# Filler matmuls that keep the PE array clocked up during the lead-in of the attention row-max pipeline

A Trainium2 kernel in raw Bass, reviewed for correctness before it was run.

## The reference

~~~python
import numpy as np
import jax
import jax.numpy as jnp
def _softmax(x, axis=-1):
    return jax.nn.softmax(x, axis=axis)
def _gelu(x):
    return jax.nn.gelu(x, approximate=True)
def _silu(x):
    return jax.nn.silu(x)
def _sigmoid(x):
    return jax.nn.sigmoid(x)
def _layernorm(x, axis=-1, eps=1e-05):
    m = jnp.mean(x, axis=axis, keepdims=True)
    v = jnp.var(x, axis=axis, keepdims=True)
    return (x - m) / jnp.sqrt(v + eps)
def _scatter_add(tgt, idx, src, axis=0):
    return tgt.at[idx].add(src)
def _segment_sum(src, seg, n):
    return jax.ops.segment_sum(src, seg, n)
kernel_name = 'mk_adaln_d1_jaxref_r8_90346e'
def setup_inputs(seed: int=0):
    np.random.seed(seed)
    _w = jnp.asarray
    def _L0_attn_setup():
        import jax, jax.numpy as jnp
        import numpy as np
        HIDDEN = 256
        N_HEADS = 16
        N_KV_HEADS = 4
        HEAD_DIM = HIDDEN // N_HEADS
        ROPE_THETA = 10000.0
        B, S = (1, 256)
        def _apply_rope(x, position_ids, theta=ROPE_THETA):
            b, s, h, hd = x.shape
            dim_half = hd // 2
            inv_freq = 1.0 / theta ** (jnp.arange(0, dim_half, 2, dtype=jnp.float32) / dim_half)
            freqs = position_ids[:, :, None].astype(jnp.float32) * inv_freq[None, None, :]
            cos = jnp.cos(freqs)[:, :, None, :]
            sin = jnp.sin(freqs)[:, :, None, :]
            x_rot = x[..., :dim_half].reshape(b, s, h, dim_half // 2, 2)
            x0, x1 = (x_rot[..., 0], x_rot[..., 1])
            rotated = jnp.stack([x0 * cos - x1 * sin, x0 * sin + x1 * cos], axis=-1)
            rotated = rotated.reshape(b, s, h, dim_half)
            return jnp.concatenate([rotated, x[..., dim_half:]], axis=-1)
        key = jax.random.key(seed)
        k0, k1, k2, k3, k4 = jax.random.split(key, 5)
        std = 0.02
        return {'hidden_states': jax.random.normal(k0, (B, S, HIDDEN), dtype=jnp.float32), 'Wq': jax.random.normal(k1, (HIDDEN, N_HEADS * HEAD_DIM), dtype=jnp.float32) * std, 'Wk': jax.random.normal(k2, (HIDDEN, N_KV_HEADS * HEAD_DIM), dtype=jnp.float32) * std, 'Wv': jax.random.normal(k3, (HIDDEN, N_KV_HEADS * HEAD_DIM), dtype=jnp.float32) * std, 'Wo': jax.random.normal(k4, (HIDDEN, HIDDEN), dtype=jnp.float32) * std}
    _L0_attn_in = _L0_attn_setup()
    def _L0_ffn_setup():
        import jax, jax.numpy as jnp
        import numpy as np
        TOP_K = 4
        key = jax.random.key(seed)
        ks = jax.random.split(key, 8)
        B, S, H = (1, 128, 256)
        E, I = (60, 176)
        I_SH = 704
        s = 0.02
        return {'hidden_states': jax.random.normal(ks[0], (B, S, H), jnp.float32), 'gate_w': jax.random.normal(ks[1], (E, H), jnp.float32) * s, 'shared_gate_w': jax.random.normal(ks[2], (1, H), jnp.float32) * s, 'w13': jax.random.normal(ks[3], (E, 2 * I, H), jnp.float32) * s, 'w2': jax.random.normal(ks[4], (E, H, I), jnp.float32) * s, 'se_gate_up_w': jax.random.normal(ks[5], (2 * I_SH, H), jnp.float32) * s, 'se_down_w': jax.random.normal(ks[6], (H, I_SH), jnp.float32) * s}
    _L0_ffn_in = _L0_ffn_setup()
    _L0_c = _w((lambda *s: np.random.randn(*s).astype(np.float32) * 0.05)(1, 256))
    _L0_wmod = _w((lambda *s: np.random.randn(*s).astype(np.float32) * 0.05)(256, 6 * 256) * 256 ** (-0.5))
    _d = {'L0_attn_hidden_states': _L0_attn_in['hidden_states'], 'L0_attn_Wq': _L0_attn_in['Wq'], 'L0_attn_Wk': _L0_attn_in['Wk'], 'L0_attn_Wv': _L0_attn_in['Wv'], 'L0_attn_Wo': _L0_attn_in['Wo'], 'L0_ffn_gate_w': _L0_ffn_in['gate_w'], 'L0_ffn_shared_gate_w': _L0_ffn_in['shared_gate_w'], 'L0_ffn_w13': _L0_ffn_in['w13'], 'L0_ffn_w2': _L0_ffn_in['w2'], 'L0_ffn_se_gate_up_w': _L0_ffn_in['se_gate_up_w'], 'L0_ffn_se_down_w': _L0_ffn_in['se_down_w'], 'L0_c': _L0_c, 'L0_wmod': _L0_wmod}
    _x0 = _d['L0_attn_hidden_states']
    _d['L0_attn_hidden_states'] = jax.random.normal(jax.random.fold_in(jax.random.key(seed), 1), (1, 1024, 256), dtype=_x0.dtype)
    del _x0
    return _d
def reference(L0_attn_hidden_states, L0_attn_Wq, L0_attn_Wk, L0_attn_Wv, L0_attn_Wo, L0_ffn_gate_w, L0_ffn_shared_gate_w, L0_ffn_w13, L0_ffn_w2, L0_ffn_se_gate_up_w, L0_ffn_se_down_w, L0_c, L0_wmod):
    def _L0_attn_ref(hidden_states, Wq, Wk, Wv, Wo):
        import jax, jax.numpy as jnp
        import numpy as np
        HIDDEN = 256
        N_HEADS = 16
        N_KV_HEADS = 4
        HEAD_DIM = HIDDEN // N_HEADS
        ROPE_THETA = 10000.0
        B, S = (1, 256)
        def _apply_rope(x, position_ids, theta=ROPE_THETA):
            b, s, h, hd = x.shape
            dim_half = hd // 2
            inv_freq = 1.0 / theta ** (jnp.arange(0, dim_half, 2, dtype=jnp.float32) / dim_half)
            freqs = position_ids[:, :, None].astype(jnp.float32) * inv_freq[None, None, :]
            cos = jnp.cos(freqs)[:, :, None, :]
            sin = jnp.sin(freqs)[:, :, None, :]
            x_rot = x[..., :dim_half].reshape(b, s, h, dim_half // 2, 2)
            x0, x1 = (x_rot[..., 0], x_rot[..., 1])
            rotated = jnp.stack([x0 * cos - x1 * sin, x0 * sin + x1 * cos], axis=-1)
            rotated = rotated.reshape(b, s, h, dim_half)
            return jnp.concatenate([rotated, x[..., dim_half:]], axis=-1)
        b, s, _ = hidden_states.shape
        groups = N_HEADS // N_KV_HEADS
        q = (hidden_states @ Wq).reshape(b, s, N_HEADS, HEAD_DIM)
        k = (hidden_states @ Wk).reshape(b, s, N_KV_HEADS, HEAD_DIM)
        v = (hidden_states @ Wv).reshape(b, s, N_KV_HEADS, HEAD_DIM)
        position_ids = jnp.broadcast_to(jnp.arange(s)[None, :], (b, s))
        q = _apply_rope(q, position_ids)
        k = _apply_rope(k, position_ids)
        if groups > 1:
            k = jnp.repeat(k, groups, axis=2)
            v = jnp.repeat(v, groups, axis=2)
        scale = 1.0 / jnp.sqrt(jnp.float32(HEAD_DIM))
        scores = jnp.einsum('bshd,bthd->bhst', q, k) * scale
        attn = jax.nn.softmax(scores, axis=-1)
        out = jnp.einsum('bhst,bthd->bshd', attn, v)
        out = out.reshape(b, s, HIDDEN)
        return out @ Wo
    def _L0_ffn_ref(hidden_states, gate_w, shared_gate_w, w13, w2, se_gate_up_w, se_down_w):
        import jax, jax.numpy as jnp
        import numpy as np
        TOP_K = 4
        orig_shape = hidden_states.shape
        E, H = gate_w.shape
        I = w2.shape[2]
        x = hidden_states.reshape(-1, H)
        M = x.shape[0]
        gu = x @ se_gate_up_w.T
        I_sh = se_down_w.shape[1]
        shared = jax.nn.silu(gu[:, :I_sh]) * gu[:, I_sh:] @ se_down_w.T
        shared = shared * jax.nn.sigmoid(x @ shared_gate_w.T)
        logits = x @ gate_w.T
        probs = jax.nn.softmax(logits.astype(jnp.float32), axis=-1)
        weights, sel = jax.lax.top_k(probs, TOP_K)
        cw = jnp.zeros((M, E), jnp.float32).at[jnp.arange(M)[:, None], sel].add(weights)
        def step(acc, ews):
            w13_e, w2_e, cw_e = ews
            gu_e = x @ w13_e.T
            h = jax.nn.silu(gu_e[:, :I]) * gu_e[:, I:]
            return (acc + cw_e[:, None] * (h @ w2_e.T), None)
        sparse, _ = jax.lax.scan(step, jnp.zeros((M, H), jnp.float32), (w13, w2, cw.T))
        return (shared + sparse).reshape(orig_shape)
    x = L0_attn_hidden_states
    mod = (_silu(L0_c) @ L0_wmod).reshape(L0_c.shape[0], 6, 1, -1)
    sa, ca, ga, sb, cb, gb = (mod[:, 0], mod[:, 1], mod[:, 2], mod[:, 3], mod[:, 4], mod[:, 5])
    ga = (2 * (ga >= 0) - 1) * jnp.maximum(jnp.abs(ga), 0.25)
    gb = (2 * (gb >= 0) - 1) * jnp.maximum(jnp.abs(gb), 0.25)
    h = _layernorm(x, axis=-1) * (1 + ca) + sa
    x = x + ga * _L0_attn_ref(h, L0_attn_Wq, L0_attn_Wk, L0_attn_Wv, L0_attn_Wo)
    h = _layernorm(x, axis=-1) * (1 + cb) + sb
    x = x + gb * _L0_ffn_ref(h, L0_ffn_gate_w, L0_ffn_shared_gate_w, L0_ffn_w13, L0_ffn_w2, L0_ffn_se_gate_up_w, L0_ffn_se_down_w)
    return x
_drawn_inputs = setup_inputs
def setup_inputs(seed=0):
    import zlib
    import numpy as np
    out = dict(_drawn_inputs(seed))
    spreads = {}
    factors = {'L0_attn_Wq': 8.0,
     'L0_attn_Wk': 8.0,
     'L0_attn_Wv': 8.0,
     'L0_attn_Wo': 8.0,
     'L0_ffn_gate_w': 8.0,
     'L0_ffn_shared_gate_w': 8.0,
     'L0_ffn_w13': 8.0,
     'L0_ffn_w2': 8.0,
     'L0_ffn_se_gate_up_w': 8.0,
     'L0_ffn_se_down_w': 8.0,
     'L0_c': 8.0,
     'L0_wmod': 8.0}
    for name, (base, spread) in spreads.items():
        noise = np.random.default_rng([zlib.crc32(name.encode()), seed]).standard_normal(out[name].shape)
        drawn = base * np.exp(spread * noise) if base else spread * noise
        out[name] = jnp.asarray(drawn.astype(out[name].dtype))
    for name, factor in factors.items():
        out[name] = (out[name] * factor).astype(out[name].dtype)
    return out
~~~

## The kernel before

This version passed the check below.

Parts that the change does not touch are left out, as marked.

~~~python
import concourse.bass as bass
from concourse import mybir
from contextlib import ExitStack
FULL = 30
def blocks_of(full, experts):
    halves = (experts - full) // 2
    pairs = (full + halves) // 2
    blocks, one, two = [], 0, full
    for q in range(pairs):
        blocks.append([one])
        one += 1
        if (q + 1) * halves // pairs > q * halves // pairs:
            blocks.append([two, two + 1])
            two += 2
        else:
            blocks.append([one])
            one += 1
    return blocks + [[r] for r in range(one, full)]
def adaln_layer(nc, x_in, cos_in, sin_in, c_in, wmod_in, wqkv_in, wo_in, wr_in, segu_in, sedn_in,
                w_in, plan_in, h2rows, ychoice, out):
    f32, bf16, i32, u32 = mybir.dt.float32, mybir.dt.bfloat16, mybir.dt.int32, mybir.dt.uint32
    ALU, ACT, AX = mybir.AluOpType, mybir.ActivationFunctionType, mybir.AxisListType
    S, D = x_in.shape
    P = 128
    NT, NC = S // P, D // P
    HD, NH, NG = 16, 16, 4
    HP = 32
    AR = 4 * HD
    BM = 2 * HD
    BR = BM + 2
    NP = NH // 2
    QKV = (NH + 2 * NG) * HD
    NE, TOPK = 60, 4
    I = (w_in.shape[2] - D - D // 2) // (2 * NC)
    I13 = 2 * I
    OWN = 112
    REST = I - OWN
    OWN_AT = (0, I + REST)
    HALF = P // 2
    W_OWN, W_REST = NC * I13, NC * I13 + D
    WL = W_REST + D // 2
    ISH = segu_in.shape[1] // 2
    SHH = ISH // 2
    NSC = (ISH + P - 1) // P
    SLAST = ISH - (NSC - 1) * P
    MAXOV = 33
    HOLDS = blocks_of(FULL, NE)
    SPARE = len(HOLDS)
    NBLK = SPARE + 1
    LOADS = [r for held in HOLDS for r in held]
    BLOCK_OF = [b for b, held in enumerate(HOLDS) for r in held]
    EPS = 1e-5
    RING = 10
    BUFS = RING
    XBUFS, FIRST = 2 * RING, RING
    U = 2 * NG
    LEAD = NT + 2
    STEPS = U * NT
    Q_FILL, O_FILL = [4 * NT + 5], []
    fills = 4 * LEAD + 1
    for n in range(STEPS):
        half = 2 * (n + LEAD < STEPS)
        fills += half
        if n % NT == 1 and n > NT:
# ... lines 65 to 70 left out
    EARLY = NT - 3
    WARM = 16
    AT_BANK, WO_BANK, H2_BANK, LG_BANK, LAST_BANK = (5, 7, 5, 4), (5, 7, 5, 4), (4, 5, 5, 4), (7, 6), 4
    NB = SPARE + MAXOV
    LATE = SPARE % BUFS
    LATE_X = SPARE % XBUFS
    NBP = -(-NB // BUFS) * BUFS
    BY_ACT = (2, 3, 4, 5)
    LAST_OUT = (0, 1, 2, 3, 4, 5, 6, 7)
    ctx = ExitStack()
    with ctx:
        def sb(name, shape, dt=f32):
            return ctx.enter_context(nc.sbuf_tensor(name, shape, dt))
        def ps(name, shape):
            return ctx.enter_context(nc.psum_tensor(name, shape, f32))
        def sem(name):
            return ctx.enter_context(nc.semaphore(name))
# ... lines 88 to 91 left out
        QS = sb("QS", [P, 3 * 4 * 512 * 2], bf16)
        QT = sb("QT", [P, NP, S], bf16)
        QSB = sb("QSB", [P, NT, NH, AR], bf16)
        QTB = sb("QTB", [P, 2, 2, 512], bf16)
        KT = sb("KT", [P, NG, S], bf16)
        negm = sb("negm", [P, 2, 4, 4])
        SC = sb("SC", [P, 2048])
        VA = sb("VA", [P, NT, NG, HP])
        QSA = QS[:, 0:NT * NH * BM].rearrange("p (t h c) -> p t h c", t=NT, h=NH)
        QSf = QS[:, :].bitcast(f32)
        PT = [QSf[:, 2048 * b:2048 * b + 2048].rearrange("p (j q) -> p j q", j=4) for b in range(3)]
        OT = sb("OT", [P, 512])
        MOD = sb("MOD", [P, 2, D])
# ... lines 105 to 145 left out
        KSA = SC[:, :].bitcast(bf16)[:, 0:NT * NG * 3 * HD].rearrange("p (t g c) -> p t g c", t=NT, g=NG)
        KSB = QS[:, NT * NH * AR:NT * NH * AR + NT * NG * AR].rearrange("p (t g c) -> p t g c", t=NT, g=NG)
# ... lines 148 to 157 left out
        AT = qkv[:, :, :].rearrange("p t n -> p (t n)")[:, 0:NT * D].rearrange("p (t n) -> p t n", t=NT)
        KTB = xh[:, :, :].rearrange("p t n -> p (t n)").bitcast(bf16).rearrange("p (g s) -> p g s", g=NG)
# ... lines 160 to 163 left out
        PR = QSBf[:, 0:2 * TOPK * NE].rearrange("p (b k e) -> p b k e", b=2, k=TOPK)
# ... lines 165 to 175 left out
        XG = carve(P, D, RING) + [qkvf[:, D * b:D * b + D] for b in range(XBUFS - RING)]
        XGT = carve(P, D, 2)
        YS = carve(P, D, 4) + [xhf[:, D * b:D * b + D] for b in range(BUFS - 4)]
        HS, HST = carve(P, 2 * I, 2), carve(P, 4 * P, 2)
        SL = [OT[:, I * b:I * b + I] for b in range(2)]
# ... lines 181 to 193 left out
        YG = [ringf[:, TOPK * D * t:TOPK * D * (t + 1)].rearrange("p (k n) -> p k n", k=TOPK) for t in range(NT)]
        EP = [ps(f"EP{p}", [P, 2, 512]) for p in range(2)]
        M2 = ps("M2", [P, 2, 512])
        PM = ps("PM", [P, 2, 512])
        BANK = [EP[0][:, 0], EP[0][:, 1], EP[1][:, 0], EP[1][:, 1], M2[:, 0], M2[:, 1], PM[:, 0], PM[:, 1]]
        PV = BANK[6]
        YP = [PM[:, :, P * i:P * i + P] for i in range(2)]
        MR = [BANK[4], BANK[5], BANK[7]]
# ... lines 202 to 211 left out
        s_kb, s_qb, s_neg, s_negh, s_div, s_rsum, s_minus1 = (sem(n) for n in ("s_kb", "s_qb", "s_neg", "s_negh", "s_div", "s_rsum", "s_minus1"))
        s_qk, s_qkA, s_turn, s_k1, s_ropes = (sem(n) for n in ("s_qk", "s_qkA", "s_turn", "s_k1", "s_ropes"))
        s_k0 = sem("s_k0")
        m_fill, m_free, a_free, s_negm = sem("m_fill"), sem("m_free"), sem("a_free"), sem("s_negm")
# ... lines 216 to 228 left out
        QK = [(0, "K", 0, 0), (0, "Q", 0, 0), (0, "Q", 0, 2), (0, "K", 0, 2), (0, "Q", 0, 4), (0, "Q", 0, 6),
              (1, "K", 0, 0), (1, "K", 0, 2), (0, "K", 1, 0), (0, "K", 1, 2), (1, "K", 1, 0), (1, "K", 1, 2),
              (1, "Q", 0, 0), (1, "Q", 0, 2), (1, "Q", 0, 4), (1, "Q", 0, 6)]
        QK_COUNT, MOD_AT = (6, 6, 8, 8, 10, 12, 13, 15, 16, 16), (1, 1, 2, 3, 4, 4, 5, 6)
# ... lines 233 to 237 left out
        HALVES = [slice(NT // 2 * h, NT // 2 * (h + 1)) for h in range(2)]
# ... lines 239 to 244 left out
        def rope_parts(tt, lo=0, hi=NH + NG):
# ... lines 246 to 248 left out
            R = [rt[h][:, k, tt.start - 4 * h:tt.stop - 4 * h].rearrange("p t (h i) -> p t h i", i=4)[:, :, lo:hi] for k in range(4)]
# ... lines 250 to 461 left out
        def _(act):
# ... lines 463 to 474 left out
            def qk(n):
                act.wait_ge(s_qk, n + 1)
                dst, src = qk_evac(QK[n], BANK[n % 4])
                nc.scalar.activation(dst, src, ACT.Copy).then_inc(s_qkA, 1)
            rows_T1(0)
            rows_T1(1)
# ... lines 481 to 627 left out
        def _(dve):
# ... lines 629 to 712 left out
            def take_output():
# ... lines 714 to 717 left out
                nc.vector.tensor_tensor(AT[:, 4 * qh:4 * qh + 4, 4 * HD * g:4 * HD * (g + 1)].rearrange("p t (j d) -> p t j d", j=4),
                                        o[:, :, :, 0:HD], rsum[:, 0].unsqueeze(3).to_broadcast([P, 4, 4, HD]), ALU.mult).then_inc(m_free, 1)
            for k in range(LEAD):
                row_max(k, (2, 3))
                row_max(k, (0, 1))
                if k == NT:
                    ring[0] += 1
            for n in range(STEPS):
                k = n + LEAD
                if k < STEPS:
                    row_max(k, (2, 3))
# ... lines 729 to 921 left out
            def hidden_T(p1, b, experts=2):
                dve.wait_ge(m_ht, p1)
                H = BANK[4 + b]
# ... lines 925 to 984 left out
                return nc.vector.tensor_tensor(x[:, both, :], x[:, both, :], YG2[:, both, 0, :], ALU.add)
            def last_shared_out(t, ends):
                dve.wait_ge(s_dn, t + 1)
                ins = nc.vector.scalar_tensor_tensor(out=x[:, t, :], in0=BANK[6 + t % 2][:, 0:D], scalar=sgate[:, 0, t:t + 1],
                                                     in1=x[:, t, :], op0=ALU.mult, op1=ALU.add)
                ins.then_inc(s_fin if ends else s_sh, 1)
            shared_mul(5)
            dve.wait_ge(s_weight, NT)
            combine((0, 1), (0, 1))
            shared_mul(6)
            add_up(2).then_inc(s_fin, 2)
            shared_out(5)
            shared_mul(7)
            add_up(4).then_inc(s_fin, 2)
            combine((6, 7), ())
            last_shared_out(6, True)
            last_shared_out(7, True)
        @block.tensor
        def _(pe):
            mm, tr = nc.tensor.matmul, nc.tensor.transpose
            I_ = ident[:, :]
            def transpose_tiles(src, bank, tp):
                for t in range(2):
                    for c in range(NC):
                        o = (t * NC + c) * P
                        ins = tr(bank[:, o:o + P], src[:, 2 * tp + t, c * P:(c + 1) * P], I_)
                return ins
            def mod_columns(k, bank, parts=((0, 0), (0, 1), (1, 0), (1, 1))):
                for m, d in parts:
                    for c in range(NC):
                        o = (k + m) * D + d * P
                        at = (2 * (k > 0) + m) * NC + d
                        ins = mm(bank[:, at:at + 1], wmod[:, c, o:o + P], ccol[:, 3, c:c + 1], start=c == 0, stop=c == NC - 1)
                return ins
            pe.wait_ge(s_const, 2)
            for n in range(WARM):
                mm(BANK[7].rearrange("p (a n) -> p a n", a=4), onesb[:, :], onesb[:, :].unsqueeze(1).to_broadcast([P, 4, P]), start=True, stop=True)
            pe.wait_ge(s_crep, 1)
            pe.wait_ge(ld_mod[0], 16)
            def keep_busy(n, bank=BANK[7]):
                for _ in range(n):
                    mm(bank[:, P:4 * P].rearrange("p (a n) -> p a n", a=3), onesb[:, :], onesb[:, :].unsqueeze(1).to_broadcast([P, 3, P]), start=True, stop=True)
            for m in range(2):
                for d in range(NC):
                    ins = mod_columns(0, BANK[0], ((m, d),))
                    if (m, d) != (1, NC - 1):
                        keep_busy(1)
            ins.then_inc(s_mod, 1)
            keep_busy(4)
            pe.wait_ge(s_ident, 2)
            def rows_T1(tp):
                pe.wait_ge(s_h, tp + 1)
                transpose_tiles(xh, BANK[3 + tp], tp).then_inc(s_tr, 1)
            rows_T1(0)
            rows_T1(1)
            keep_busy(3)
            pe.wait_ge(ld_qkv, 16)
            pe.wait_ge(s_modc, 1)
            def later_mod(i):
                if i == 0:
                    pe.wait_ge(ld_mod[1], 16)
                    pe.wait_ge(s_qkvev, NT)
                if i == 4:
                    pe.wait_ge(s_modev, 1)
                if i < 4:
                    b, c = divmod(i, NC)
                    k = (2, 5)[b]
                    ins = mm(BANK[6][:, b * D:(b + 1) * D], crep[:, c, :], wmod[:, c, k * D:(k + 1) * D], start=c == 0, stop=c == NC - 1)
                else:
                    ins = mod_columns(3, BANK[6], (divmod(i - 4, NC),))
                if i % 4 == 3:
                    ins.then_inc(s_mod, 1)
            def transpose_qk(item, bank, done):
                h, kind, part, j = item
                b = bank.bitcast(bf16)
                if kind == "Q":
                    pe.wait_ge(*((s_qs, 3) if h else (s_split, 4)))
                else:
                    pe.wait_ge(*((s_kb, h + 1) if part else (s_k1, 3) if h else (s_split, 4)))
                for i in range(2):
                    for t in range(4):
                        o = (4 * i + t) * P
                        if kind == "Q":
                            parts = [QSA[:, 4 * h + t, 2 * (j + i) + n // 2, 0:BM] for n in range(4)]
                        elif part == 0:
                            parts = [KSA[:, 4 * h + t, j + i, HD * (n % 2):HD * (n % 2) + BM] for n in range(4)]
                        else:
                            parts = [KSB[:, 4 * h + t, j + i, :]] * 2
                        n = P // len(parts)
                        for m, src in enumerate(parts):
                            ins = tr(b[n * m:n * m + n, o:o + P], src, identb[:, :])
                ins.then_inc(done, 1)
            def transpose_later(n):
                if n >= 5:
                    pe.wait_ge(s_qkA, n - 4)
                elif n == 4:
                    pe.wait_ge(s_k0, 1)
                transpose_qk(QK[n], BANK[n % 4], s_qk)
            for t in range(NT):
                if t == 4:
                    rows_T1(2)
                    rows_T1(3)
                pe.wait_ge(s_trev, max(t // 2 + 1, t - 3))
                for c in range(NC):
                    ins = mm(BANK[(7 + t) % 8][:, 0:QKV], hT[:, c, t * P:(t + 1) * P], wqkv[:, c, :], start=c == 0, stop=c == NC - 1)
                ins.then_inc(s_qkv, 1)
                if t == NT - 2:
                    pe.wait_ge(s_ident, 3)
                    pe.wait_ge(s_qkvev, 3)
                    for n in range(2):
                        transpose_later(n)
            pe.wait_ge(s_qkvev, 7)
            pe.wait_ge(s_k0, 1)
            pe.wait_ge(s_qkA, 1)
            pe.wait_ge(s_pad, 3)
            took = []
            def fill(taker):
                n = len(took)
                took.append(taker)
                if n >= 3:
                    pe.wait_ge(took[n - 3], took[:n - 2].count(took[n - 3]))
                return MR[n % 3]
            def scores_for_max(k, heads):
                u, q, c = max_part(k)
                g, qh = q_unit(u)
                q0 = (4 * qh + q) * P
                for j in heads:
                    rows = slice(AR * (j % 2), AR * (j % 2) + AR)
                    mm(fill(m_free), QT[rows, 2 * g + j // 2, q0:q0 + P], KT[rows, g, 512 * c:512 * c + 512], start=True, stop=True).then_inc(m_fill, 1)
            def transpose_B(u):
                g, qh = q_unit(u)
                pe.wait_ge(s_qb, qh + 1)
                pe.wait_ge(s_negm, u + 1)
                b = fill(a_free).bitcast(bf16)
                for j in range(2):
                    for t in range(4):
                        o = (4 * j + t) * P
                        h = 4 * g + 2 * j
                        ins = tr(b[0:AR + BR, o:o + P], QSB[:, 4 * qh + t, h:h + 2, :].rearrange("p h c -> p (h c)")[:, 0:AR + BR], identb[:, :])
                ins.then_inc(m_fill, 1)
            def transpose_output(u):
                pe.wait_ge(s_atev, u + 1)
                b = fill(a_free if u < U - 1 else m_free)
                if u == U - 1:
                    b = BANK[LAST_BANK]
                    pe.wait_ge(s_tr2ev, 1)
                for t in range(4):
                    ins = tr(b[:, t * P:(t + 1) * P], OT[:, t * P:(t + 1) * P], I_)
                ins.then_inc(m_fill, 1)
            def scores(n, p):
                u, tt = divmod(n, NT)
                g, qh = q_unit(u)
                if n:
                    pe.wait_ge(e_done, 2 * (n - 1) + p + 1)
                keys, queries = slice(tt * P, (tt + 1) * P), slice(512 * qh, 512 * qh + 512)
                for i in range(2):
                    rows = slice(AR * i, AR * i + AR)
                    mm(EP[p][:, i, :], KT[rows, g, keys], QT[rows, 2 * g + p, queries], start=True, stop=False)
                for i in range(2):
                    rows = slice(AR * i, AR * i + BR)
                    ins = mm(EP[p][:, i, :], KTB[rows, g, keys], QTB[rows, u % 2, p, :], start=False, stop=True)
                ins.then_inc(e_fill, 1)
            def output(n):
                u, tt = divmod(n, NT)
                g, qh = q_unit(u)
                pe.wait_ge(e_done, 2 * n + 2)
                if tt == 0 and u:
                    pe.wait_ge(s_atev, u)
                for j in range(4):
                    ins = mm(PV[HP * j:HP * j + HP, :], VA[:, tt, g, :], PT[n % 3][:, j, :], start=tt == 0, stop=tt == NT - 1)
                ins.then_inc(pv_step, 1)
            def attention_T(tp):
                transpose_tiles(AT, BANK[AT_BANK[tp]], tp).then_inc(s_at, 1)
            def project(tp, tiles=(0, 1)):
                pe.wait_ge(s_wog, 1)
                pe.wait_ge(s_trev, NT // 2 + tp + 1)
                for t in tiles:
                    for c in range(NC):
                        ins = mm(BANK[WO_BANK[tp]][:, t * D:(t + 1) * D], hT[:, c, (2 * tp + t) * P:(2 * tp + t + 1) * P],
                                 wo[:, c, :], start=c == 0, stop=c == NC - 1)
                if t == 1:
                    ins.then_inc(s_ao, 1)
            def rows_T2(tp):
                pe.wait_ge(s_h2, tp // 2 + 1)
                transpose_tiles(AT, BANK[H2_BANK[tp]], tp).then_inc(s_tr2, 1)
            for k in range(LEAD):
                if k == NT // 2:
                    pe.wait_ge(s_qkA, QK.index((1, "K", 0, 0)))
                first, last = (QK_COUNT[k - 1] if k else 2), QK_COUNT[k]
                scores_for_max(k, (2, 3))
                mods = [i for i, at in enumerate(MOD_AT) if at == k]
                for i in mods[:1]:
                    later_mod(i)
                for n in range(first, (first + last + 1) // 2):
                    transpose_later(n)
                scores_for_max(k, (0, 1))
                for n in range((first + last + 1) // 2, last):
                    transpose_later(n)
                for i in mods[1:]:
                    later_mod(i)
                if k == NT:
                    transpose_B(0)
            pe.wait_ge(s_qkA, len(QK) - 1)
            pe.wait_ge(a_free, 1)
            scores(0, 0)
            scores(0, 1)
            pe.wait_ge(s_va, 4)
            pe.wait_ge(s_modev, 2)
            for n in range(STEPS):
                k = n + LEAD
                u = n // NT
                if n:
                    if n % NT == 0:
                        pe.wait_ge(a_free, 2 * u)
                    scores(n, 0)
                    scores(n, 1)
                if k < STEPS:
                    scores_for_max(k, (2, 3))
                if n:
                    output(n - 1)
                if n % NT == 1 and n > NT:
                    transpose_output(u - 1)
                if n % NT == NT - 2 and n < STEPS - 2:
                    transpose_B(u + 1)
                if k < STEPS:
                    scores_for_max(k, (0, 1))
                if n == STEPS - 10:
                    pe.wait_ge(m_free, took.count(m_free))
                    pe.wait_ge(s_div, U // 2)
                    attention_T(0)
                if n == STEPS - 9:
                    pe.wait_ge(a_free, took.count(a_free))
                    attention_T(1)
                if n in (STEPS - 8, STEPS - 7):
                    project(0, (n - STEPS + 8,))
                if n in (STEPS - 6, STEPS - 5):
                    project(1, (n - STEPS + 6,))
                if n == STEPS - 1:
                    pe.wait_ge(a_free, took.count(a_free))
                    rows_T2(0)
                    rows_T2(1)
            output(STEPS - 1)
            def logits(tiles):
                for t in tiles:
                    pe.wait_ge(s_tr2ev, t // 2 + 1)
                    for c in range(NC):
                        ins = mm(BANK[LG_BANK[t // 4]][:, t * (NE + 1):(t + 1) * (NE + 1)], h2T[:, c, t * P:(t + 1) * P], wr[:, c, :],
                                 start=c == 0, stop=c == NC - 1)
                return ins
            def shared_half(t, part, a):
                for c in range(NC):
                    o = part * ISH + a * SHH
                    ins = mm(EP[part][:, a, 0:SHH], h2T[:, c, t * P:(t + 1) * P], segu[:, c, o:o + SHH], start=c == 0, stop=c == NC - 1)
                return ins
            def shared_in(t, part, done):
                if t:
                    pe.wait_ge(s_shh if part else s_silu, t)
                shared_half(t, part, 0)
                shared_half(t, part, 1).then_inc(done, 1)
            pe.wait_ge(ld_sh, 48)
            pe.wait_ge(s_tr2ev, 1)
            shared_half(0, 0, 0)
            transpose_output(U - 1)
            shared_half(0, 0, 1).then_inc(s_gate, 1)
            pe.wait_ge(s_div, U - 1)
            pe.wait_ge(m_free, took.count(m_free))
            pe.wait_ge(s_tr2ev, 2)
            attention_T(2)
            attention_T(3)
            pe.wait_ge(ld_wr, 16)
            logits(range(NT // 2)).then_inc(s_lg, 1)
            project(2)
            project(3)
            shared_in(0, 1, s_up)
            shared_in(1, 0, s_gate)
            rows_T2(2)
            rows_T2(3)
            pe.wait_ge(s_shh, 1)
            shared_half(1, 1, 0)
            logits(range(NT // 2, NT)).then_inc(s_lg, 1)
            shared_half(1, 1, 1).then_inc(s_up, 1)
            def counts_and_ranks():
                pe.wait_ge(s_mask, 2)
                for t in range(NT):
                    mm(BANK[6][:, 0:NE], onesb[:, :], mask[:, t, :], start=t == 0, stop=t == NT - 1)
                for t in range(NT):
                    ins = mm(BANK[6][0:NE, 64:65], mask[:, t, :], onesb[:, 0:1], start=t == 0, stop=t == NT - 1)
                ins.then_inc(s_count, 1)
                mm(BANK[7][:, 0:NT * NE].rearrange("p (t e) -> p t e", t=NT), upper[:, :], mask, start=True, stop=False)
                for t in range(NT - 1):
                    n = NT - 1 - t
                    mm(BANK[7][:, (t + 1) * NE:NT * NE].rearrange("p (t e) -> p t e", t=n), onesb[:, :],
                       mask[:, t, :].unsqueeze(1).to_broadcast([P, n, NE]), start=False, stop=False)
            def places():
                pe.wait_ge(s_route, 1)
                mm(BANK[6][:, 128:128 + NE], onesb[0:NE, :], ahead_of, start=True, stop=True).then_inc(s_look, 1)
            def shares():
                pe.wait_ge(s_plan, 1)
                pe.wait_ge(s_route, 2)
                mm(BANK[7][:, 0:NT * NE].rearrange("p (t e) -> p t e", t=NT), planb[:, 0, :], perm.unsqueeze(1).to_broadcast([NE, NT, NE]),
                   start=False, stop=True)
                for k in (1, 2):
                    mm(BANK[6][:, 128 + 64 * k:128 + 64 * k + NE], planb[:, k, :], perm, start=True, stop=True)
                pe.wait_ge(s_route, 3)
                mm(BANK[6][0:1, 320:320 + NE], who, identb[0:NE, 0:NE], start=True, stop=True).then_inc(s_look, 1)
            def shared_T(t):
                pe.wait_ge(s_shh, t + 1)
                if t:
                    pe.wait_ge(s_shT, t)
                for c in range(NSC):
                    o = min(c * P, ISH - P)
                    ins = tr(BANK[4 + c // 4][:, (c % 4) * P:(c % 4 + 1) * P], shh[t % 2][:, o:o + P], I_)
                ins.then_inc(s_shtr, 1)
            def shared_chunks(t, chunks):
                for c in chunks:
                    ins = mm(BANK[6 + t % 2][:, 0:D], shT_of[t][:, c, :], sedn[:, c, :], start=c == 0, stop=c == NSC - 1)
                return ins
            def shared_down(t):
                if t == 0:
                    pe.wait_ge(s_gated, 1)
                pe.wait_ge(s_shT, t + 1)
                if t >= 2:
                    pe.wait_ge(s_sh, t - 1)
                else:
                    pe.wait_ge(s_route, 5 + t)
                shared_chunks(t, range(NSC)).then_inc(s_dn, 1)
            shared_T(0)
            shared_in(2, 0, s_gate)
            shared_in(2, 1, s_up)
            counts_and_ranks()
            places()
            shared_T(1)
            shares()
            shared_in(3, 0, s_gate)
            shared_down(0)
            def cells(h):
                pe.wait_ge(s_one, h + 1)
                pe.wait_ge(s_lo, h + 1)
                if h == 0:
                    pe.wait_ge(s_hi, 1)
                if h == 0:
                    pe.wait_ge(s_shT, 3)
                for i in range(16 * h, 16 * h + 16):
                    ins = mm(BANK[5][:, 256:256 + 2 * NB], by_row[:, i, :], values[:, i].rearrange("p v b -> p (v b)"),
                             start=i == 0, stop=i == NT * TOPK - 1)
                if h == 1:
                    ins.then_inc(s_cells, 1)
            shared_in(3, 1, s_up)
            shared_down(1)
            shared_T(2)
            shared_in(4, 0, s_gate)
            shared_down(2)
            cells(0)
            cells(1)
            pe.wait_ge(s_shh, 4)
            shared_half(4, 1, 0)
            pe.wait_ge(s_read, 1)
            shared_T(3)
            shared_half(4, 1, 1).then_inc(s_up, 1)
            shared_down(3)
            shared_T(4)
            def rows(b, q, ld, n):
                pe.wait_ge(ld, n)
                for c in range(NC):
                    ins = tr(BANK[2 + b][:, c * P:(c + 1) * P], XG[q][:, c * P:(c + 1) * P], I_)
                ins.then_inc(m_xt, 1)
            def lanes_of(e):
                held = [k for k in range(NE) if BLOCK_OF[k] == e] if e < SPARE else [NE]
                n = P // len(held)
                return [(k % RING, k // RING + 1, n * i, n) for i, k in enumerate(held)]
            alone = [(0, 0, 0, P)]
            def gate_up(e1, b, lanes):
                pe.wait_ge(m_xtev, e1)
                for r, loads, lo, n in lanes:
                    if loads:
                        pe.wait_ge(ld_w[r], 16 * loads)
                for c in range(NC):
                    for r, loads, lo, n in lanes:
                        ins = mm(BANK[b][lo:lo + n, 0:I13], XGT[b][:, c * P + lo:c * P + lo + n], w[:, r, c * I13:(c + 1) * I13],
                                 start=c == 0, stop=c == NC - 1)
                ins.then_inc(m_gu, 1)
            def hidden_T(e, b, experts=2):
                pe.wait_ge(m_h, e)
                H = BANK[4 + b]
                for i in range(experts):
                    tr(H[0:OWN, i * P:(i + 1) * P], HS[b][:, OWN_AT[i]:OWN_AT[i] + OWN], I_)
                tr(H[0:experts * REST, 2 * P:3 * P], HS[b][:, OWN:OWN + experts * REST], I_).then_inc(m_ht, 1)
            def halves_of(lanes):
                r, loads, lo, n = lanes[0]
                return lanes if len(lanes) > 1 else [(r, loads, lo, n // 2), (r, loads, lo + n // 2, n // 2)]
            def down_own(p1, b, blocks):
                pe.wait_ge(m_htev, p1)
                for i, lanes in enumerate(blocks):
                    for d in range(NC):
                        for r, loads, lo, n in lanes:
                            mm(BANK[6 + d][lo:lo + n, P * i:P * i + P], HST[b][0:OWN, i * P + lo:i * P + lo + n],
                               w[0:OWN, r, W_OWN + P * d:W_OWN + P * d + P], start=i == 0, stop=False, skip_group_check=True)
            def down_rest(p1, b, blocks):
                pe.wait_ge(m_rest, p1)
                for i, lanes in enumerate(blocks):
                    for d in range(NC):
# ... lines 1386 to 1457 left out
def kernel(**inputs):
# ... lines 1459 to 1462 left out
    S, D = a["attn_hidden_states"].shape[1:]
    P, NC = 128, D // 128
    E, I2, _ = a["ffn_w13"].shape
    I = I2 // 2
# ... lines 1467 to 1499 left out
    args = [nc.dram_tensor("in_" + k, v.shape, f32, kind="ExternalInput").ap() for k, v in arrays.items()]
    tables = [nc.dram_tensor(k, shape, f32, kind="Internal").ap() for k, shape in
              (("h2rows", (S, D)), ("ychoice", (S * 4, D)))]
    o = nc.dram_tensor("out", (S, D), f32, kind="ExternalOutput").ap()
# ... lines 1504 to 1507 left out
~~~

## The change

During the `LEAD` trips before the main attention loop, TensorE mostly waits for row maxima and for Q/K evacuations, so its clock gate may fall back to half rate before the dense score matmuls start. The change adds short dummy matmuls of ones to the end of trips 3 to 8. Trip 3 uses `BANK[0]` once its Q/K transpose has been taken out. Trips 4 to 8 use `BANK[6]`, which the attention output does not need until the main loop, and `keep_busy` writes only columns 128 to 511, clear of the modulation columns.

~~~diff
--- before.py
+++ after.py
@@ -1181,8 +1181,13 @@
                 for n in range((first + last + 1) // 2, last):
                     transpose_later(n)
                 for i in mods[1:]:
                     later_mod(i)
+                if k == 3:
+                    pe.wait_ge(s_qkA, 4)
+                    keep_busy(3, BANK[0])
+                if 4 <= k < LEAD - 1:
+                    keep_busy(2, BANK[6])
                 if k == NT:
                     transpose_B(0)
             pe.wait_ge(s_qkA, len(QK) - 1)
             pe.wait_ge(a_free, 1)
~~~

## The check

The check is the build for the chip, then a run in the instruction-level simulator with its race detector on. The run must end, and the outputs must be finite and agree with the reference within bounds. The ways it can end:

A. it passes
B. a data race: two accesses to the same memory (SBUF, PSUM or DRAM) that nothing orders, a PSUM bank conflict among them
C. a semaphore race: a wait that different increments can meet, or an increment or clear that is not ordered with a wait and can change what the wait sees
D. deadlock or hang: instructions wait on each other for ever, whether the build finds the cycle, the simulator stops, or the run times out
E. NaN or inf turns up in an output or on the way
F. wrong values: finite, but they differ from the reference by more than the check allows
G. a read of memory that was never written or still holds another tile's data, or an access out of bounds
H. the build refuses the kernel: no space, an operand or instruction that the hardware rules do not allow, or a check of the builder such as low-precision accumulation
I. the chip stops the program with an error

## The review, before the run

With NT = 8, LEAD = 10. The new code runs `keep_busy(3, BANK[0])` at k = 3 and `keep_busy(2, BANK[6])` at k = 4 to 8. Each dummy matmul writes columns 128..511 on all 128 partitions with `start=True, stop=True`.

**BANK[0] at k = 3.** The bank belongs to QK items n = 0, 4, 8, 12 (`BANK[n % 4]`). Item 0 has its own semaphore, `s_k0`. The reuse rule `pe.wait_ge(s_qkA, n - 4)` and the final wait for `len(QK) - 1` show that `s_qkA >= n` means item n is out. So `s_qkA >= 4` proves that item 4 has left the bank. Item 8 is transposed at k = 4 (`QK_COUNT` goes 8, 8, 10), later on the same engine, and fills the whole bank. Safe.

**Deadlock from the new wait.** Items up to 7 are transposed by the end of k = 2. The next thing PE does, at k = 4, is wait for `s_qkA` to reach 6. A wait for 4 just before that adds no cycle.

**BANK[6], earlier owners.** The last QKV projection (t = 7) uses bank (7+7)%8 = 6. `later_mod(0)` waits `s_qkvev` for NT, so that read is closed. The gate products i = 0..3 fill all 512 columns by k = 3. `later_mod(4)` waits `s_modev` for 1 before k = 4's filler. Safe for k = 4 and 5.

**Accumulation bits.** `start=True` clears the bank's written bits. Each `mod_columns` call closes its two-matmul group before any filler is issued, and its results sit in columns 4..7. The filler overwrites no data there. No wrong sum follows.

**BANK[6] from k = 6 on: least trusted.** `MOD_AT = (1, 1, 2, 3, 4, 4, 5, 6)` puts i = 7 at k = 6 as the first mod of that trip. It raises `s_mod`, so an evacuating engine may now read columns 4..7 of `BANK[6]`. The matching completion is `s_modev` reaching 2. PE waits for it only after the whole LEAD loop, at `pe.wait_ge(s_modev, 2)` before PV is used. The fillers at k = 6, 7 and 8 write the same bank, on the same quadrants, before that wait.

Other waits could order it only by accident:
- After i = 7 in k = 6, item 12 waits `s_qkA >= 8`.
- Fills 26 and 27 wait `m_free` for 24 and 25, which are row maxima of matmuls issued before i = 7.
- At k = 7, items 13 and 14 wait for 9 and 10. At k = 8, item 15 waits for 11.

The visible VectorE LEAD loop holds only `row_max` calls, and GpSimd has no PSUM port, so the reader is probably ScalarE. The mods are issued just ahead of items 8 and 12, which suggests it reads between `qk(11)` and `qk(12)`. None of PE's waits through k = 8 covers that point.

Disjoint columns do not help. The Trainium skill's PSUM page says that two engines in one bank and quadrant collide whatever the address. The rest of this kernel respects that: `cells` waits `s_shT` for 3 although it uses other columns of `BANK[5]`.

One layout would be safe: the hidden reader takes the columns only after the `transpose_B(0)` fill, which PE issues after k = 8's filler. The stop at `LEAD - 1` is compatible with that, but no visible line establishes it.

**Other checks.** Operand shapes match the existing `keep_busy` calls. `onesb` is ready from `s_const`. The fillers do not touch the `took` counts. PV's first matmul uses `start=True`, so filler values never reach an output.

Chances: A 0.32, B 0.59, C 0.01, D 0.02, E 0.01, F 0.02, G 0.01, H 0.01, I 0.01.

Forecast: B

## The result

The version failed with a data race.

~~~text
PsumBankConflict: PSUM bank conflict (core 0): Activation READ(PM) and the earlier PE WRITE(PM) both use PSUM bank 6, partitions 0-31, and nothing orders them: the earlier instruction is PE instruction #537 and engine Activation is only synchronized with PE instructions through #535. Two engines may not access one 2048-byte PSUM bank within the same 32-partition quadrant at the same time, reads included and whether or not their bytes overlap (here partitions 0-127 on PE and 0-127 on Activation): the bank is one single-ported RAM per partition and the hardware does not arbitrate. On trn2 the NEFF runs to completion and NRT reports TRAINIUM_NC_ERROR_TYPE_PSUM_COLLISION (NRT_EXEC_COMPLETED_WITH_ERR, code 1004), a colliding read can return corrupted data and a colliding Activation or DVE write is mostly dropped; measured for every pairing of a PE write, an Activation read or write and a DVE read or write in one block, clean across quadrants and across banks. Order the two with a semaphore wait, or put them on different banks. (neuron-cc's scheduler fences such pairs, in a pass concourse does not run; Tile serializes the accesses to each PSUM bank.)
Prior Instruction I-4477 :  PE Matmult out=[dt.float32@PM_set+128:[[1024, 128], [1, 384]]] in=[dt.bfloat16@onesb_set:[[128, 128], [0, 3], [1, 128]], dt.bfloat16@onesb_set:[[128, 128], [1, 128]]] start_tensor_calc=True stop_tensor_calc=True tile_size=(128, 128) tile_position=(0, 0) 
Current Instruction I-1675 : ACT Activation wait:S[s_mod]>=3 out=[dt.float32@modc_set+6:[[12, 128], [1, 4]]] in=[dt.float32@PM_set+4:[[1024, 128], [1, 4]], 0, 1, 0] func=ActivationFunctionType.Copy  update:S[s_modev]++1
~~~

## The repair

A later version passed the same check. Against the failing version:

~~~diff
--- before.py
+++ after.py
@@ -1179,21 +1179,26 @@
                     transpose_later(n)
                 scores_for_max(k, (0, 1))
                 for n in range((first + last + 1) // 2, last):
                     transpose_later(n)
                 for i in mods[1:]:
                     later_mod(i)
                 if k == 3:
                     pe.wait_ge(s_qkA, 4)
                     keep_busy(3, BANK[0])
-                if 4 <= k < LEAD - 1:
+                if k in (4, 5):
+                    keep_busy(3, BANK[6])
+                if k == NT - 1:
+                    pe.wait_ge(s_qkA, 12)
+                    keep_busy(2, BANK[0])
+                if k == NT:
+                    pe.wait_ge(s_modev, 2)
                     keep_busy(2, BANK[6])
-                if k == NT:
                     transpose_B(0)
             pe.wait_ge(s_qkA, len(QK) - 1)
             pe.wait_ge(a_free, 1)
             scores(0, 0)
             scores(0, 1)
             pe.wait_ge(s_va, 4)
             pe.wait_ge(s_modev, 2)
             for n in range(STEPS):
                 k = n + LEAD
~~~

## Why

**The fault.** The failing line pair is `if 4 <= k < LEAD - 1:` / `keep_busy(2, BANK[6])`. `BANK[6]` is `PM[:, 0]`, and each filler writes its columns 128..511. The same bank holds modulation columns 4..7, written by `later_mod(4)` to `later_mod(7)`.

`s_mod` is raised three times: after the opening `mod_columns`, at i = 3 and at i = 7. By `MOD_AT`, i = 7 falls in trip k = 6. The tool's Activation waits `S[s_mod]>=3`, reads `PM_set+4`, four columns, and raises `s_modev`. PE waits for `s_modev` to reach 2 only after the LEAD loop, at `pe.wait_ge(s_modev, 2)`. Fillers at k = 7 and 8 are issued before it.

**Which filler.** TensorE instructions can be counted, taking every matmul and transpose as one:

| Section | Count | Total |
|---|---|---|
| Warm-up, opening mods and fillers, `rows_T1`, QKV, items 0 and 1 | 16+8+3+4+8+3+16+8+64 | 130 |
| k = 0 | 132 | 262 |
| k = 1 | 6 | 268 |
| k = 2 | 69 | 337 |
| k = 3 | 8 | 345 |
| k = 4 | 42 | 387 |
| k = 5 | 40 | 427 |
| k = 6 | 40 | 467 |
| k = 7 | 70 | 537 |

PE instruction #537 is therefore the second filler of k = 7, and #535 is the last transpose of item 14, which raises `s_qk` to 15. ScalarE being synchronized through #535 fits its having done `qk(14)`, with `act.wait_ge(s_qk, n + 1)`, before the modulation read. That part of the Activation program is not shown, so this placement is an inference.

It follows that the k = 6 fillers, #466 and #467, were ordered before the read. They were covered only by the place of the read in ScalarE's program, not by a wait meant for them. The k = 4 and 5 fillers come before i = 7 on PE, so `s_mod` >= 3 covers them. Nothing orders #536 and #537 with the read: they follow the last increment that ScalarE saw, and PE has no wait for the read ahead of them.

**The repair.**
- `if k in (4, 5):` keeps `BANK[6]` only where the increment of i = 7 follows the fillers. This removes k = 6 and k = 7 from the bank. Raising 2 to 3 has nothing to do with the fault.
- At k = 7 the filler moves to `BANK[0]`, behind `pe.wait_ge(s_qkA, 12)`. That bank held items 0, 4, 8 and 12. Since item 5 waits for 1 to reuse the bank of item 1, a count of 12 means item 12 is out. The next visible user is `scores(0, 0)`, on PE itself.
- At k = `NT` the added `pe.wait_ge(s_modev, 2)` puts the last filler after the read.
- Folding `transpose_B(0)` under the same `if k == NT:` is layout only.

This is a cure: each remaining filler is separated from the read by a semaphore or by a different bank. The repaired version passed.

**Not settled.** The run reported one pair. The k = 8 fillers also precede the wait, and no visible PE wait orders them, but no run shows a conflict there. Adding the `s_modev` wait before the k = 7 fillers while keeping `BANK[6]` might suffice as well (not run).

## On a chip

It can do harm: the Trainium skill's PSUM page reports a TensorE write against a ScalarE read of one bank and quadrant as a `PSUM_COLLISION`, with status 1004, even at disjoint columns; colliding readers mostly get wrong data, in a smaller share of the elements for smaller footprints. Here the read fills `modc`, so a corrupted value would enter the modulation. Whether the two really overlap in time on a chip is not shown by anything above.

## The review in hindsight

The review chose B and named the mechanism. The deciding step was: "PE waits for it only after the whole LEAD loop, at `pe.wait_ge(s_modev, 2)` before PV is used." From there it listed several later PE waits and argued, from its guess of the read's place, that none ordered the read before the fillers, and it rejected disjoint columns as a defence.

One detail was a guess that the message contradicts: "which suggests it reads between `qk(11)` and `qk(12)`". In that case ScalarE would have been synchronized only through i = 7, PE instruction #431 by the count, and the k = 6 fillers would be at fault. The message gives #535, the end of item 14. The read came later than guessed, the k = 6 fillers were in fact ordered, and the reported pair involves k = 7. The review worded the reader's place as a suggestion, and that part of the ScalarE program is left out, so the guess could not be checked.

A firmer form of the argument needed no guess about `qk(11)` and `qk(12)`. For a filler issued after the third `s_mod` increment to be ordered, either ScalarE must wait before the read for something PE issues with or after the filler, or PE must wait before the filler for `s_modev` to reach 2 or for something that follows the read. No PE line before the fillers waits for `s_modev` to reach 2; whether the first holds depends on ScalarE lines that are left out, and for the k = 6 fillers it did hold.

## What to carry to other kernels

When dummy matmuls are added to keep the PE array busy, treat each as a full writer of its PSUM bank: list every pending read or write of that bank by another engine and find the wait that separates them. By the Trainium skill's PSUM page, disjoint columns give no protection within a bank and quadrant. With respect to one read, a filler issued on the same engine before the matmul whose increment the read waits for is covered by that wait. For one issued after it, look for another ordering, such as a wait on the reader's completion; a move to another bank raises the same question for that bank. A wait that stands later, where the bank's next real user begins, does not cover fillers placed ahead of it.
